# A change to a kernel

A Trainium2 kernel in raw Bass. Each change is traced through the code before it is run; then its result is given, and at the end why.

## The inputs

From the reference program:

~~~python
kernel_name = 'mk_perceiver_d1_seqx_r4_9c0083'
~~~

The reference program's inputs, by name, type and shape:

~~~text
x: float32 [2, 256, 256]
ctx_1024: float32 [2, 4096, 256]
L0_xattn_w_q: float32 [256, 1024]
L0_xattn_w_k: float32 [256, 1024]
L0_xattn_w_v: float32 [256, 1024]
L0_xattn_w_o: float32 [1024, 256]
L0_attn_Wq: float32 [256, 1024]
L0_attn_Wkv: float32 [256, 2048]
L0_attn_Wo: float32 [1024, 256]
L0_attn_pre_proj: float32 [16, 16]
L0_attn_post_proj: float32 [16, 16]
L0_attn_mem_k: float32 [16, 16, 64]
L0_attn_mem_v: float32 [16, 16, 64]
L0_ffn_w_gate: float32 [768, 256]
L0_ffn_w_up: float32 [768, 256]
L0_ffn_w_down: float32 [256, 768]
~~~

## The kernel

This version passes the check below. Parts that the changes do not touch are left out, as marked.

~~~python
from contextlib import ExitStack
import concourse.bass as bass
from concourse import mybir
F32 = mybir.dt.float32
F32R = mybir.dt.float32r
ALU = mybir.AluOpType
ACT = mybir.ActivationFunctionType
X = mybir.AxisListType.X
P = 128
BATCH, SEQ, D = 2, 256, 256
CTX = 4096
HEADS, DH = 16, 64
INNER = HEADS * DH
TOK_TILES = BATCH * SEQ // P
QT = SEQ // P
DC = D // P
PAIRS = HEADS // 2
SCALE = DH ** -0.5
# ... lines 19 to 22 left out
    def sbuf(self, name, shape, dtype=F32):
        return self.stack.enter_context(self.nc.sbuf_tensor(name, shape, dtype))
    def psum(self, name, shape, dtype=F32):
        return self.stack.enter_context(self.nc.psum_tensor(name, shape, dtype))
    def sem(self, name):
        return self.stack.enter_context(self.nc.semaphore(name))
def wait_past(eng, sem, value):
    if not isinstance(value, int) or value > 0:
        eng.wait_ge(sem, value)
NORMALISED = 3 * TOK_TILES
def normalise_rows(dve, x, out, stats, moments, chain, inverse_std):
    n = 0
    for t in range(TOK_TILES):
        dve.bn_stats(stats[:, t, :], x[:, t, :]).then_inc(chain, 1)
    n += TOK_TILES
    dve.wait_ge(chain, n)
    for t in range(TOK_TILES):
        dve.bn_aggr(moments[:, t, :], stats[:, t, :]).then_inc(chain, 1)
    n += TOK_TILES
    dve.wait_ge(inverse_std, 3)
    for t in range(TOK_TILES):
        dve.tensor_scalar(out[:, t, :], x[:, t, :], moments[:, t, 0:1], moments[:, t, 1:2],
                          ALU.subtract, ALU.mult).then_inc(chain, 1)
    assert n + TOK_TILES == NORMALISED
def invert_std(pool, moments, power, chain, inverse_std):
    pool.memset(power[:, :], -0.5).then_inc(inverse_std, 1)
    pool.wait_ge(chain, 2 * TOK_TILES)
    pool.tensor_scalar(moments[:, :, 1], moments[:, :, 1], EPS, None, ALU.add).then_inc(inverse_std, 1)
    pool.wait_ge(inverse_std, 2)
    pool.tensor_tensor(moments[:, :, 1], moments[:, :, 1], power[:, :], ALU.pow).then_inc(inverse_std, 1)
def cross_attention(nc, x, ctx_in, w_q, w_k, w_v, w_o, x_res, ident):
    CHUNK = 512
    STEPS = CTX // CHUNK
    KT = CHUNK // P
    LOAD = 4
    LOADS = CTX // P // LOAD
# ... lines 59 to 64 stand in the diff
        ctx_rows = r.sbuf("ctx_rows", [P, LOAD, D])
        ctxT_hi = r.sbuf("ctxT_hi", [P, DC, CTX], F32R)
        ctxT_lo = r.sbuf("ctxT_lo", [P, DC, CTX], F32R)
        k_split = r.sbuf("k_split", [P, 2, CTX], F32R)
# ... lines 69 to 105 stand in the diff
        norm_chain = r.sem("norm_chain")
        inverse_std = r.sem("inverse_std")
        xT_made = r.sem("xT_made")
        xT_copied = r.sem("xT_copied")
        ctxT_made = r.sem("ctxT_made")
        ctx_high = r.sem("ctx_high")
# ... lines 112 to 126 stand in the diff
        max_done = r.sem("max_done")
        max_chain = r.sem("max_chain")
        maxT_made = r.sem("maxT_made")
        max_ready = r.sem("max_ready")
        scores_made = r.sem("scores_made")
        exp_done = r.sem("exp_done")
        sum_done = r.sem("sum_done")
        fold_done = r.sem("fold_done")
        pv_done = r.sem("pv_done")
        den_made = r.sem("den_made")
        recip_done = r.sem("recip_done")
# ... lines 138 to 152 stand in the diff
        def rows_of(n):
            slot = slot_of(n)[0]
            return ctx_rows[:, :, :] if slot == 0 else more_rows[slot - 1]
        def load_before(n):
# ... lines 157 to 167 stand in the diff
            act.wait_ge(ctxT_made, n + 1)
            for c, bank in enumerate(context_banks(n)):
                act.activation(ctxT_hi[:, c, n % LOADS * CHUNK:(n % LOADS + 1) * CHUNK], bank, ACT.Copy
                               ).then_inc(ctx_high, 1)
        def context_low(dve, n):
            keys = slice(n % LOADS * CHUNK, (n % LOADS + 1) * CHUNK)
            for c, bank in enumerate(context_banks(n)):
                dve.wait_ge(ctx_high, DC * n + c + 1)
# ... lines 176 to 215 stand in the diff
            pool.memset(neg_max[:, :, :], 0.0).then_inc(consts_ready, 1)
            pool.memset(ones[:, :], 1.0).then_inc(consts_ready, 1)
            pool.wait_ge(consts_ready, 2)
            pool.memset(k_ones[DH:P, A, :].bitcast(F32), 0.0).then_inc(consts_ready, 1)
            pool.wait_ge(consts_ready, 3)
            invert_std(pool, moments, power, norm_chain, inverse_std)
            pool.wait_ge(inverse_std, 3)
# ... lines 223 to 241 stand in the diff
        def _(act):
# ... lines 243 to 320 stand in the diff
                dve.wait_ge(recip_done, before + 1)
                wait_past(dve, y_made, before)
                dve.tensor_tensor(outT[:, :], out_ps[:, SEQ:2 * SEQ], recip, ALU.mult).then_inc(outT_ready, 1)
            def add_output(before, b):
                dve.wait_ge(y_made, before + 1)
                dst = x_res[:, b * QT:(b + 1) * QT, :]
# ... lines 327 to 403 stand in the diff
                    for c in range(DC):
                        last = pe.transpose(context_banks(n)[c][:, t * P:(t + 1) * P],
                                            rows_of(n)[:, t, c * P:(c + 1) * P], ident[:, :])
                last.then_inc(ctxT_made, 1)
            def transpose_x():
                pe.wait_ge(norm_chain, NORMALISED)
                for c in range(DC):
                    for t in range(TOK_TILES):
# ... lines 412 to 487 stand in the diff
                pe.wait_ge(outT_ready, it + 1)
                pe.wait_ge(wo_loaded, 16 * (it + 1))
                for qt in range(QT):
                    last = mm(out_ps[:, qt * D:(qt + 1) * D], outT[:, qt * P:(qt + 1) * P], wo_pair[:, :],
# ... lines 492 to 550 stand in the diff
MEM = 16
KEYS = MEM + SEQ
ROWS = P // HEADS
GPS = 2
STEP_ROWS = GPS * ROWS
SA_STEPS = SEQ // STEP_ROWS
RING = 3
LOW = -3.0e38
FF = 768
FC = FF // P
BLOCK = 32
NB = FF * D // P // BLOCK
W_MAX = 2.0 ** 3 - 1.0
ROUND = 1.5 * 2.0 ** 23
TINY = 1e-12
WT_BANKS = FF * D // P // 512
GATE, UP, DOWN = range(3)
W_OPS = 9
W_PARTS = 6
def load_ffn_weight(sp, dst, w, loaded):
    sp.dma_start(dst.rearrange("p (t i) -> p t i", t=w.shape[0] // P),
                 w.rearrange("(t p) i -> p t i", p=P)).then_inc(loaded, 16)
def quantise_weight(dve, part, w, scales, chain, done):
    blocks = [P, NB, BLOCK]
    w = w.rearrange("p (b k) -> p b k", k=BLOCK)
    top, bottom, scale, inverse = (scales[:, n, :] for n in range(4))
    if part == 0:
        dve.tensor_reduce(top, w, X, ALU.max).then_inc(chain, 1)
    elif part == 1:
        dve.tensor_reduce(bottom, w, X, ALU.min).then_inc(chain, 1)
    elif part == 2:
# ... lines 582 to 584 left out
        dve.tensor_scalar(scale, top, 1.0 / W_MAX, TINY, ALU.mult, ALU.max).then_inc(chain, 1)
        dve.wait_ge(chain, done + 4)
        dve.reciprocal(inverse, scale).then_inc(chain, 1)
    elif part == 3:
        dve.wait_ge(chain, done + 5)
        dve.tensor_tensor(w, w, inverse.unsqueeze(2).to_broadcast(blocks), ALU.mult).then_inc(chain, 1)
    elif part == 4:
        dve.wait_ge(chain, done + 6)
        dve.tensor_scalar(w, w, ROUND, ROUND, ALU.add, ALU.subtract).then_inc(chain, 1)
        dve.wait_ge(chain, done + 7)
        dve.tensor_scalar(w, w, W_MAX, -W_MAX - 1.0, ALU.min, ALU.max).then_inc(chain, 1)
    else:
        dve.wait_ge(chain, done + 8)
        dve.tensor_tensor(w, w, scale.unsqueeze(2).to_broadcast(blocks), ALU.mult).then_inc(chain, 1)
def transpose_weight(pe, w, row_tiles, k, out, ident):
    width = FF * D // P // row_tiles
    c, t = k // row_tiles, k % row_tiles
    return pe.transpose(out, w[:, t * width + c * P:t * width + (c + 1) * P], ident[:, :])
def self_attention(nc, w_q, w_kv, w_o, pre_proj, post_proj, mem_k, mem_v, w_gate, w_up, hidden_wT,
                   x_res, ident):
    with ExitStack() as stack:
        r = Resources(nc, stack)
        shared = r.sbuf("shared", [P, 3 * HEADS * P])
        wq_sb = shared[:, 0:DC * INNER].rearrange("p (c n) -> p c n", c=DC)
        wkv_sb = shared[:, DC * INNER:3 * DC * INNER].rearrange("p (c n) -> p c n", c=DC)
        mixed = [shared[:, 0:HEADS * SEQ].rearrange("p (k i) -> p k i", k=HEADS),
                 shared[:, HEADS * SEQ:].rearrange("p (k i) -> p k i", k=HEADS)]
# ... lines 612 to 617 left out
        xn = normed[:, 0:TOK_TILES * D].rearrange("p (t d) -> p t d", t=TOK_TILES)
        xnT = normed[:, TOK_TILES * D:].rearrange("p (c n) -> p c n", c=DC)
# ... lines 620 to 656 left out
        xT_made = r.sem("xT_made2")
        xT_copied = r.sem("xT_copied2")
# ... lines 659 to 673 left out
        exp_done = r.sem("exp_done2")
# ... lines 675 to 682 left out
        y_made = r.sem("y_made2")
        y_added = r.sem("y_added2")
# ... lines 685 to 687 left out
        NQK = 2 * PAIRS
# ... lines 689 to 709 left out
        def _(sp):
            sp.dma_start(wq_sb, w_q.rearrange("(c p) n -> p c n", p=P)).then_inc(wq_in, 16)
# ... lines 712 to 721 left out
            for b in range(BATCH):
                for t in range(QT):
                    if b > 0:
                        sp.wait_ge(mix_made, (b - 1) * SA_STEPS + (t + 1) * SA_STEPS // QT)
                    for h in range(HEADS):
                        n = (b * QT + t) * PAIRS + h // 2
                        sp.wait_ge(dots_copied[n % 2], n // 2 + 1)
                        keys = dot_keys(t)
# ... lines 730 to 755 left out
        def copy_projection(copy, n):
            kind, m = projections[n]
            src = projection_bank(n)
# ... lines 759 to 769 left out
        def copy_dots(eng, scaled_copy, n):
            t = n // PAIRS % QT
            pair = n % PAIRS
            keys = dot_keys(t)
# ... lines 774 to 784 left out
        def _(act):
# ... lines 786 to 793 left out
            def exponentials(n):
                keys = step_keys(n % SA_STEPS)
# ... lines 796 to 832 left out
        def _(dve):
# ... lines 834 to 870 left out
            def maximum(n):
                keys = step_keys(n % SA_STEPS)
# ... lines 873 to 925 left out
        def _(pe):
            mm = pe.matmul
# ... lines 928 to 941 left out
            def project(n):
# ... lines 943 to 948 left out
                if n >= 4:
                    back = 4 if n < NQK else 2
# ... lines 951 to 1061 left out
def gated_ffn(nc, w_down, hidden_wT, x_res, out, ident):
    A_MAX = 2.0 ** 15 - 1.0
    U_STEPS = 65536.0
    N = BATCH * SEQ
    TOP, BOTH, SCL, INV = FC, FC + 1, FC + 2, FC + 3
    with ExitStack() as stack:
# ... lines 1068 to 1071 left out
        xn = r.sbuf("xn3", [P, TOK_TILES, D])
# ... lines 1073 to 1106 left out
        y_made = r.sem("y_made3")
        y_added = r.sem("y_added3")
        stored = r.sem("stored")
        INPUT, GATES, UPS, GATED, PRODUCT = range(5)
        CHUNKS = [TOK_TILES * D // 512, FC, FC, FC, FC]
        BEFORE = [sum(CHUNKS[:n]) for n in range(6)]
        PIECES = [1, 3, 0, 3, TOK_TILES]
        PASSES = 3
# ... lines 1115 to 1346 left out
def kernel(**inputs):
# ... lines 1348 to 1353 left out
    for name in _INS:
        a = _np.ascontiguousarray(inputs[name])
        arrays[f"in_{name}_dram"] = a
        args.append(nc.dram_tensor(f"in_{name}_dram", a.shape, _mybir.dt.from_np(a.dtype), kind="ExternalInput").ap())
    for i, (shape, dtype) in enumerate(_OUTS):
        dt = _mybir.dt.from_np(_np.dtype(dtype))
        args.append(nc.dram_tensor(f"out_{i}_dram", shape, dt, kind="ExternalOutput").ap())
# ... lines 1361 to 1364 left out
~~~

## The check

Each version is built for the chip and then run in the instruction-level simulator with its race detector on. The run must end, and the outputs must be finite and agree with the reference within bounds. A version can fail by a data race, a semaphore race, a deadlock, NaN or inf, wrong values, a read of memory that it has not written, or a refusal by the build. The simulator fills memory that was never written with NaN and refuses most reads of bytes that still belong to an earlier tile.

## Change 1, to the kernel above

~~~diff
--- before.py
+++ after.py
@@ -59,6 +59,10 @@
     HALF = CTX // P // 2
     PAIR = 2 * DH
     V_TILES = HALF // STEPS
+    UNITS = 2 * STEPS
+    SUMS = UNITS - 1
+    RING_P = 4
+    LOOPED = 4
     A, B = 0, 1
     with ExitStack() as stack:
         r = Resources(nc, stack)
@@ -69,37 +73,38 @@
         k_ones = r.sbuf("k_ones", [P, 2, CTX], F32R)
         v_near = r.sbuf("v_near", [P, HALF, PAIR])
         v_far = r.sbuf("v_far", [P, 2, HALF, PAIR])
-        q_twice = r.sbuf("q_twice", [P, 2, SEQ], F32R)
-        q_low_max = r.sbuf("q_low_max", [P, 2, SEQ], F32R)
-        probs = r.sbuf("probs", [P, 2, 2, KT * SEQ])
-        more_rows = [probs[:, n, h, :].rearrange("p (t d) -> p t d", t=LOAD) for n in range(2) for h in range(2)]
-        prob_sum = r.sbuf("prob_sum", [P, 2, KT * SEQ])
-        xn = prob_sum[:, 0, :].rearrange("p (t d) -> p t d", t=TOK_TILES)
+        q_twice = r.sbuf("q_twice", [P, 2, 2, SEQ], F32R)
+        q_low_max = r.sbuf("q_low_max", [P, 2, 2, SEQ], F32R)
+        probs = r.sbuf("probs", [P, RING_P, 2, 2 * SEQ])
+        more_rows = [probs[:, n, :, :].rearrange("p a (t d) -> p (a t) d", d=D) for n in range(RING_P)]
+        k_staged_rows = [probs[:, n, 0, :] for n in range(2)]
+        prob_sum = r.sbuf("prob_sum", [P, 2, 2 * SEQ])
+        xn = prob_sum[:, :, :].rearrange("p a (t d) -> p (a t) d", d=D)
+        recip = prob_sum[:, 0, SEQ:2 * SEQ]
         xnT = r.sbuf("xnT", [P, DC, BATCH * SEQ])
         stats = r.sbuf("stats", [P, TOK_TILES, 6])
         moments = r.sbuf("moments", [P, TOK_TILES, 2])
         power = r.sbuf("power", [P, TOK_TILES])
-        w_raw = r.sbuf("w_raw", [P, DC, 4 * PAIR])
+        wkv_raw = r.sbuf("wkv_raw", [P, DC, 3 * PAIR])
         w_hi = r.sbuf("w_hi", [P, DC, 3 * PAIR], F32R)
         w_lo = r.sbuf("w_lo", [P, DC, 3 * PAIR], F32R)
-        wq_pair = r.sbuf("wq_pair", [P, DC, 2 * DH])
+        wq_pair = r.sbuf("wq_pair", [P, DC, PAIR])
         wo_pair = r.sbuf("wo_pair", [P, D])
         step_max = r.sbuf("step_max", [P, QT, 2, STEPS])
         row_max = r.sbuf("row_max", [P, QT, 2])
         neg_max = r.sbuf("neg_max", [P, QT, P])
-        k_staged_b = [prob_sum[DH:P, B, n * CHUNK:(n + 1) * CHUNK] for n in range(2)]
-        recip = prob_sum[:, A, 2 * SEQ:3 * SEQ]
         outT = r.sbuf("outT", [P, SEQ])
         ones = r.sbuf("ones", [P, DH])
         scores = [r.psum("scores_a", [P, 2, CHUNK]), r.psum("scores_b", [P, 2, CHUNK])]
         k_ps = [r.psum("k_ps0", [P, CHUNK]), r.psum("k_ps1", [P, CHUNK])]
         v_ps = r.psum("v_ps", [P, CHUNK])
         out_ps = r.psum("out_ps", [P, CHUNK])
-        flat_scores = [s[:, :, :].rearrange("p a b -> p (a b)") for s in scores]
+        q_ps = k_ps[1][:, 0:SEQ]
         x_loaded = r.sem("x_loaded")
         SLOTS = 1 + len(more_rows)
         ctx_loaded = [r.sem(f"ctx_loaded{slot}") for slot in range(SLOTS)]
-        w_loaded = r.sem("w_loaded")
+        wkv_loaded = r.sem("wkv_loaded")
+        wq_loaded = r.sem("wq_loaded")
         wo_loaded = r.sem("wo_loaded")
         ones_a = r.sem("ones_a")
         consts_ready = r.sem("consts_ready")
@@ -112,15 +117,14 @@
         ctx_low = r.sem("ctx_low")
         w_high = r.sem("w_high")
         w_low = r.sem("w_low")
-        wq_copied = r.sem("wq_copied")
         q_made = r.sem("q_made")
         q_high = r.sem("q_high")
         q_low = r.sem("q_low")
         k_made = r.sem("k_made")
         k_high = r.sem("k_high")
         k_staged = r.sem("k_staged")
-        k_low = [r.sem("k_low_a"), r.sem("k_low_b")]
-        k_copied = r.sem("k_copied")
+        k_low = r.sem("k_low")
+        k_copied = [r.sem(f"k_copied{j}") for j in range(STEPS)]
         v_made = r.sem("v_made")
         v_copied = r.sem("v_copied")
         pre_made = r.sem("pre_made")
@@ -138,15 +142,29 @@
         outT_ready = r.sem("outT_ready")
         y_made = r.sem("y_made")
         y_added = r.sem("y_added")
+        def is_first(n):
+            return isinstance(n, int) and n == 0
+        def is_last(i):
+            return isinstance(i, int) and i == PAIRS - 1
+        def next_pair(b, i):
+            if not is_last(i):
+                return b, i + 1
+            return (b + 1, 0) if b < BATCH - 1 else None
         def v_before(b, i):
             return b * (PAIRS + 1) * STEPS + (0 if is_first(i) else (i + 1) * STEPS)
-        def v_pieces(b, i, parity, j):
-            for_next = not (isinstance(i, int) and i == PAIRS - 1)
+        def v_pieces(i, parity, j):
             if is_first(i):
-                return [(2 * j, parity, for_next), (2 * j + 1, 1 - parity, False)]
-            return [(j, parity, for_next)]
-        def v_bank(m):
-            return (out_ps, v_ps)[m % 2]
+                return [(2 * j, parity, True), (2 * j + 1, 1 - parity, False)]
+            return [(j, parity, not is_last(i))]
+        def v_order(i, parity):
+            spots = {}
+            for j in range(STEPS):
+                at = min(j + 2, STEPS)
+                pieces = v_pieces(i, parity, j)
+                for n, (m, half, for_next) in enumerate(pieces):
+                    before = len(pieces) > 1 and n == 0 and j < STEPS - 1
+                    spots.setdefault((at, before), []).append((j, m, half, for_next))
+            return spots
         def slot_of(n):
             slots = [m % SLOTS if m < LOADS else 0 for m in range(n + 1)]
             return slots[n], slots[:n].count(slots[n])
@@ -157,11 +175,12 @@
             return max(m for m in range(n) if slot_of(m)[0] == slot_of(n)[0])
         def pairs_of_batch(eng, b, body):
             body(b * PAIRS, b, 0, 0)
-            with eng.Fori(0, PAIRS // 2 - 1) as k:
+            with eng.Fori(0, LOOPED // 2) as k:
                 for parity in (1, 0):
                     i = k * 2 + (2 - parity)
                     body(b * PAIRS + i, b, i, parity)
-            body((b + 1) * PAIRS - 1, b, PAIRS - 1, 1)
+            for i in range(LOOPED + 1, PAIRS):
+                body(b * PAIRS + i, b, i, i % 2)
         def context_banks(n):
             return [k_ps[c][:, :] if n >= LOADS else scores[n % 2][:, c, :] for c in range(DC)]
         def context_high(act, n):
@@ -176,40 +195,55 @@
                 dve.tensor_tensor(ctxT_lo[:, c, keys], bank, ctxT_hi[:, c, keys].bitcast(F32), ALU.subtract
                                   ).then_inc(ctx_low, 1)
         def next_group(b, i, j):
-            last_pair = isinstance(i, int) and i == PAIRS - 1 and b < BATCH - 1
-            return (b + 1) * LOADS + j - 1 if last_pair and j > 0 else None
-        def is_first(it):
-            return isinstance(it, int) and it == 0
+            return (b + 1) * LOADS + j - 1 if is_last(i) and b < BATCH - 1 and j > 0 else None
         def last_batch(b, i):
             return b - 1 if is_first(i) else b
+        def chunk(j):
+            return slice(j * CHUNK, (j + 1) * CHUNK)
         x_tiles = x.rearrange("b (t p) d -> p (b t) d", p=P)
         ctx_tiles = ctx_in.rearrange("b (p t) d -> b p t d", p=P)
         block = stack.enter_context(nc.Block())
         @block.sync
         def _(sp):
-            def load_weights(i):
-                widths = (PAIR, PAIR, PAIR if isinstance(i, int) and i == PAIRS - 1 else 2 * PAIR)
-                for n, (w, width) in enumerate(zip((w_q, w_k, w_v), widths)):
-                    sp.dma_start(w_raw[:, :, n * PAIR:n * PAIR + width],
+            def load_kv(i):
+                for at, w, width in ((0, w_k, PAIR), (PAIR, w_v, PAIR if is_last(i) else 2 * PAIR)):
+                    sp.dma_start(wkv_raw[:, :, at:at + width],
                                  w[:, bass.ds(i * PAIR, width)].rearrange("(c p) n -> p c n", p=P)
-                                 ).then_inc(w_loaded, 16)
+                                 ).then_inc(wkv_loaded, 16)
+            def load_q(i):
+                sp.dma_start(wq_pair[:, :, :], w_q[:, bass.ds(i * PAIR, PAIR)].rearrange("(c p) n -> p c n", p=P)
+                             ).then_inc(wq_loaded, 16)
+            def load_context(n):
+                slot, before = slot_of(n)
+                if before > 0:
+                    sp.wait_ge(ctxT_made, load_before(n) + 1)
+                tiles = slice(n % LOADS * LOAD, (n % LOADS + 1) * LOAD)
+                sp.dma_start(rows_of(n), ctx_tiles[n // LOADS, :, tiles, :]).then_inc(ctx_loaded[slot], 16)
+            def body(it, b, i, parity):
+                following = next_pair(b, i)
+                for j in range(STEPS):
+                    sp.wait_ge(k_high, 2 * (STEPS * it + j) + 2)
+                    for h, half in ((A, slice(0, DH)), (B, slice(DH, P))):
+                        sp.dma_start(k_ones[half, h, chunk(j)].bitcast(F32), k_split[half, h, chunk(j)].bitcast(F32)
+                                     ).then_inc(k_copied[j], 16)
+                    if j == 0 and following is not None:
+                        sp.wait_ge(w_low, it + 1)
+                        load_kv(following[1])
+                        sp.wait_ge(q_made, it + 1)
+                        load_q(following[1])
+                    if j == 4:
+                        wait_past(sp, y_made, it)
+                        sp.dma_start(wo_pair[:, :], w_o[bass.ds(i * P, P), :]).then_inc(wo_loaded, 16)
             sp.dma_start(x_res[:, :, :], x_tiles).then_inc(x_loaded, 16)
+            for n in range(LOADS):
+                load_context(n)
+                if n == SLOTS - 1:
+                    load_kv(0)
+                    load_q(0)
             for b in range(BATCH):
-                for n in range(b * LOADS, (b + 1) * LOADS):
-                    slot, before = slot_of(n)
-                    if before > 0:
-                        sp.wait_ge(ctxT_made, load_before(n) + 1)
-                    tiles = slice(n % LOADS * LOAD, (n % LOADS + 1) * LOAD)
-                    sp.dma_start(rows_of(n), ctx_tiles[b, :, tiles, :]).then_inc(ctx_loaded[slot], 16)
-                    if n == SLOTS - 1:
-                        load_weights(0)
-                def body(it, b, i, parity):
-                    wait_past(sp, w_low, it)
-                    wait_past(sp, wq_copied, it)
-                    if not is_first(it):
-                        load_weights(i)
-                    wait_past(sp, y_made, it)
-                    sp.dma_start(wo_pair[:, :], w_o[bass.ds(i * P, P), :]).then_inc(wo_loaded, 16)
+                if b > 0:
+                    for n in range(b * LOADS, (b + 1) * LOADS):
+                        load_context(n)
                 pairs_of_batch(sp, b, body)
         @block.gpsimd
         def _(pool):
@@ -223,19 +257,23 @@
             pool.memset(k_ones[0:DH, B, :].bitcast(F32), 0.0).then_inc(consts_ready, 1)
             pool.wait_ge(consts_ready, 4)
             pool.memset(k_ones[0:1, B, :].bitcast(F32), 1.0).then_inc(consts_ready, 1)
+            def low_weights(it):
+                pool.wait_ge(w_high, it + 1)
+                pool.tensor_tensor(w_lo[:, :, :], wkv_raw[:, :, :], w_hi[:, :, :].bitcast(F32), ALU.subtract
+                                   ).then_inc(w_low, 1)
             def body(it, b, i, parity):
-                pool.wait_ge(w_high, it + 1)
-                pool.tensor_tensor(w_lo[:, :, :], w_raw[:, :, PAIR:], w_hi[:, :, :].bitcast(F32),
-                                   ALU.subtract).then_inc(w_low, 1)
-                pool.wait_ge(w_low, it + 1)
                 for j in range(STEPS):
-                    keys = slice(j * CHUNK, (j + 1) * CHUNK)
                     pool.wait_ge(k_staged, STEPS * it + j + 1)
                     pool.wait_ge(k_high, 2 * (STEPS * it + j) + 2)
-                    pool.tensor_tensor(k_split[0:DH, B, keys], k_staged_b[j % 2], k_split[DH:P, B, keys].bitcast(F32),
-                                       ALU.subtract).then_inc(k_low[B], 1)
-                pool.wait_ge(k_low[B], STEPS * (it + 1))
+                    staged = k_staged_rows[j % 2]
+                    pool.tensor_tensor(k_split[DH:P, A, chunk(j)], staged[0:DH],
+                                       k_split[0:DH, A, chunk(j)].bitcast(F32), ALU.subtract).then_inc(k_low, 1)
+                    pool.tensor_tensor(k_split[0:DH, B, chunk(j)], staged[DH:P],
+                                       k_split[DH:P, B, chunk(j)].bitcast(F32), ALU.subtract).then_inc(k_low, 1)
+                if next_pair(b, i) is not None:
+                    low_weights(it + 1)
             pool.wait_ge(consts_ready, 5)
+            low_weights(0)
             for b in range(BATCH):
                 pairs_of_batch(pool, b, body)
         @block.scalar
@@ -243,78 +281,83 @@
             act.wait_ge(consts_ready, 3)
             act.activation(k_ones[DH:DH + 1, A, :], ones[DH:DH + 1, 0:1].to_broadcast([1, CTX]), ACT.Copy
                            ).then_inc(ones_a, 1)
-            def split_weights(it, b, i):
-                act.wait_ge(w_loaded, 48 * it + 48)
-                wait_past(act, v_made, v_before(b, i))
-                act.activation(w_hi[:, :, :], w_raw[:, :, PAIR:], ACT.Copy).then_inc(w_high, 1)
-                act.activation(wq_pair[:, :, :], w_raw[:, :, 0:PAIR], ACT.Copy).then_inc(wq_copied, 1)
-            def copy_v(b, i, parity, j):
-                for m, half, for_next in v_pieces(b, i, parity, j):
-                    act.wait_ge(v_made, v_before(b, i) + m + 1)
-                    src = v_bank(m)[:, :].rearrange("p (t d) -> p t d", t=V_TILES)
-                    tiles = slice(j * V_TILES, (j + 1) * V_TILES)
-                    if for_next:
-                        act.activation(v_far[:, parity, tiles, :], src[:, :, PAIR:2 * PAIR], ACT.Copy)
-                    own = v_near[:, tiles, :] if half == parity else v_far[:, half, tiles, :]
-                    act.activation(own, src[:, :, 0:PAIR], ACT.Copy).then_inc(v_copied, 1)
-            def body(it, b, i, parity):
-                if not is_first(it):
-                    split_weights(it, b, i)
+            def high_weights(it, v_pieces_before):
+                act.wait_ge(wkv_loaded, 32 * it + 32)
+                wait_past(act, v_made, v_pieces_before)
+                act.activation(w_hi[:, :, :], wkv_raw[:, :, :], ACT.Copy).then_inc(w_high, 1)
+            def high_queries(it, parity):
                 act.wait_ge(q_made, it + 1)
                 for h in (A, B):
                     for half in (0, DH):
-                        act.activation(q_twice[half:half + DH, h, :], v_ps[h * DH:(h + 1) * DH, 0:SEQ],
+                        act.activation(q_twice[half:half + DH, parity, h, :], q_ps[h * DH:(h + 1) * DH],
                                        ACT.Copy).then_inc(q_high, 1)
+            def copy_keys(it, j):
+                act.wait_ge(k_made, STEPS * it + j + 1)
+                ps = k_ps[j % 2]
+                act.activation(k_split[0:DH, A, chunk(j)], ps[0:DH, :], ACT.Copy).then_inc(k_high, 1)
+                act.activation(k_split[DH:P, B, chunk(j)], ps[DH:P, :], ACT.Copy).then_inc(k_high, 1)
+                if j >= 2:
+                    act.wait_ge(k_low, 2 * (STEPS * it + j - 1))
+                elif not is_first(it):
+                    act.wait_ge(sum_done, SUMS * it - 3 + j)
+                    act.wait_ge(pv_done, STEPS * it - 1)
+                act.activation(k_staged_rows[j % 2], ps[:, :], ACT.Copy).then_inc(k_staged, 1)
+            def copy_v(b, i, parity, j, m, half, for_next):
+                act.wait_ge(v_made, v_before(b, i) + m + 1)
+                src = v_ps[:, :].rearrange("p (t d) -> p t d", t=V_TILES)
+                tiles = slice(j * V_TILES, (j + 1) * V_TILES)
+                if for_next:
+                    act.activation(v_far[:, parity, tiles, :], src[:, :, PAIR:2 * PAIR], ACT.Copy)
+                own = v_near[:, tiles, :] if half == parity else v_far[:, half, tiles, :]
+                act.activation(own, src[:, :, 0:PAIR], ACT.Copy).then_inc(v_copied, 1)
+            def body(it, b, i, parity):
+                following = next_pair(b, i)
+                spots = v_order(i, parity)
                 for j in range(STEPS + 1):
-                    if j < STEPS:
-                        keys = slice(j * CHUNK, (j + 1) * CHUNK)
-                        act.wait_ge(k_made, STEPS * it + j + 1)
-                        ps = k_ps[j % 2]
-                        act.activation(k_split[0:DH, A, keys], ps[0:DH, :], ACT.Copy).then_inc(k_high, 1)
-                        act.activation(k_split[DH:P, B, keys], ps[DH:P, :], ACT.Copy).then_inc(k_high, 1)
-                        if j >= 2:
-                            act.wait_ge(k_low[B], STEPS * it + j - 1)
-                        act.activation(k_staged_b[j % 2], ps[DH:P, :], ACT.Copy).then_inc(k_staged, 1)
-                    if j > 0:
-                        keys = slice((j - 1) * CHUNK, j * CHUNK)
-                        act.wait_ge(k_high, 2 * (STEPS * it + j))
-                        act.activation(k_ones[0:DH, A, keys], k_split[0:DH, A, keys].bitcast(F32), ACT.Copy
-                                       ).then_inc(k_copied, 1)
-                        act.activation(k_ones[DH:P, B, keys], k_split[DH:P, B, keys].bitcast(F32), ACT.Copy
-                                       ).then_inc(k_copied, 1)
-                    if j > 3:
-                        copy_v(b, i, parity, j - 4)
-                copy_v(b, i, parity, STEPS - 3)
-                copy_v(b, i, parity, STEPS - 2)
+                    if is_first(i) if j == 0 else j < STEPS:
+                        copy_keys(it, j)
+                    for before in (True, False):
+                        for piece in spots.get((j, before), []):
+                            copy_v(b, i, parity, *piece)
                 act.wait_ge(maxT_made, it + 1)
-                act.activation(q_low_max[DH:P, A, :], k_ps[0][DH:P, 0:SEQ], ACT.Copy).then_inc(max_ready, 1)
-                for j in range(STEPS):
-                    for h in (A, B):
-                        n = 2 * (STEPS * it + j) + h
-                        act.wait_ge(scores_made, n + 1)
-                        if j >= 2 or not is_first(it):
-                            act.wait_ge(sum_done, n - 3)
-                            act.wait_ge(pv_done, STEPS * it + j - 1)
-                        act.activation(probs[:, j % 2, h, :], flat_scores[h], ACT.Exp, scale=SCALE
-                                       ).then_inc(exp_done, 1)
-                    if j == 0:
-                        copy_v(b, i, parity, STEPS - 1)
-                    if next_group(b, i, j) is not None:
-                        context_high(act, next_group(b, i, j))
+                act.activation(q_low_max[DH:P, parity, A, :], k_ps[0][DH:P, 0:SEQ], ACT.Copy).then_inc(max_ready, 1)
+                for u in range(UNITS):
+                    act.wait_ge(scores_made, UNITS * it + u + 1)
+                    if u < 2:
+                        act.wait_ge(k_low, 2 * (STEPS * it + STEPS - 2 + u) + 2)
+                    if u >= RING_P or not is_first(it):
+                        back = u - RING_P
+                        act.wait_ge(sum_done, SUMS * it + (max(back, 1) if back >= 0 else back + 1))
+                        act.wait_ge(pv_done, STEPS * it + back // 2 + 1)
+                    act.activation(probs[:, u % RING_P, :, :], scores[u % 2][:, :, :], ACT.Exp, scale=SCALE
+                                   ).then_inc(exp_done, 1)
+                    if u == 1 and following is not None:
+                        high_queries(it + 1, 1 - parity)
+                    if u == 3 and following is not None:
+                        high_weights(it + 1, v_before(*following))
+                    if u % 2 == 1 and next_group(b, i, u // 2) is not None:
+                        context_high(act, next_group(b, i, u // 2))
                 if next_group(b, i, STEPS) is not None:
                     context_high(act, next_group(b, i, STEPS))
+                if not is_last(i):
+                    copy_keys(it + 1, 0)
+            for n in range(LOADS):
+                context_high(act, n)
+                if n == LOADS - 3:
+                    high_weights(0, 0)
+            high_queries(0, 0)
+            act.wait_ge(consts_ready, 5)
             for b in range(BATCH):
-                if b == 0:
-                    for n in range(LOADS):
-                        context_high(act, n)
-                        if n == LOADS - 3:
-                            split_weights(0, 0, 0)
-                    act.wait_ge(consts_ready, 5)
                 pairs_of_batch(act, b, body)
         @block.vector
         def _(dve):
             dve.wait_ge(x_loaded, 16)
             normalise_rows(dve, x_res, xn, stats, moments, norm_chain, inverse_std)
+            def low_queries(it, parity):
+                dve.wait_ge(q_high, 4 * it + 4)
+                for h, half in ((A, slice(0, DH)), (B, slice(DH, P))):
+                    dve.tensor_tensor(q_low_max[half, parity, h, :], q_ps[half], q_twice[half, parity, h, :].bitcast(F32),
+                                      ALU.subtract).then_inc(q_low, 1)
             def divide(before):
                 dve.wait_ge(den_made, before + 1)
                 dve.reciprocal(recip, out_ps[:, 0:SEQ]).then_inc(recip_done, 1)
@@ -327,77 +370,60 @@
                 dve.tensor_tensor(dst, dst, out_ps[:, :].rearrange("p (t d) -> p t d", t=QT), ALU.add
                                   ).then_inc(y_added, 1)
             def body(it, b, i, parity):
-                def low_queries():
-                    dve.wait_ge(q_high, 4 * it + 4)
-                    dve.tensor_tensor(q_low_max[0:DH, A, :], v_ps[0:DH, 0:SEQ], q_twice[0:DH, A, :].bitcast(F32),
-                                      ALU.subtract).then_inc(q_low, 1)
-                    dve.tensor_tensor(q_low_max[DH:P, B, :], v_ps[DH:P, 0:SEQ], q_twice[DH:P, B, :].bitcast(F32),
-                                      ALU.subtract).then_inc(q_low, 1)
                 if not is_first(it):
                     divide(it - 1)
-                for j in range(STEPS + 1):
-                    if j < STEPS:
-                        keys = slice(j * CHUNK, (j + 1) * CHUNK)
-                        n = STEPS * it + j
-                        ps = k_ps[j % 2]
-                        dve.wait_ge(k_high, 2 * n + 1)
-                        dve.tensor_tensor(k_split[DH:P, A, keys], ps[0:DH, :], k_split[0:DH, A, keys].bitcast(F32),
-                                          ALU.subtract).then_inc(k_low[A], 1)
+                for j in range(STEPS):
+                    for qt in range(QT):
+                        dve.wait_ge(pre_made, QT * (STEPS * it + j) + qt + 1)
+                        dve.tensor_reduce(step_max[:, qt, :, j], scores[qt][:, :, :], X, ALU.max).then_inc(max_done, 1)
                     if j == 1 and not is_first(it):
                         add_output(it - 1, last_batch(b, i))
-                    if j > 0:
-                        for h in (A, B):
-                            dve.wait_ge(pre_made, 2 * (STEPS * it + j - 1) + h + 1)
-                            dve.tensor_reduce(step_max[:, :, 1 - h, j - 1], scores[h][:, :, :], X, ALU.max
-                                              ).then_inc(max_done, 1)
-                    if j == 2:
-                        low_queries()
-                dve.wait_ge(max_done, 2 * STEPS * (it + 1))
+                dve.wait_ge(max_done, QT * STEPS * (it + 1))
                 dve.tensor_reduce(row_max[:, :, :], step_max[:, :, :, :], X, ALU.max).then_inc(max_chain, 1)
                 dve.wait_ge(max_chain, 2 * it + 1)
                 dve.tensor_scalar(neg_max[:, :, 0:P:DH], row_max[:, :, :], -1.0, None, ALU.mult
                                   ).then_inc(max_chain, 1)
                 dve.wait_ge(maxT_made, it + 1)
-                dve.tensor_copy(q_low_max[0:DH, B, :], k_ps[0][0:DH, 0:SEQ]).then_inc(max_ready, 1)
-                for j in range(STEPS):
-                    for h in (A, B):
-                        n = 2 * (STEPS * it + j) + h
-                        dve.wait_ge(exp_done, n + 1)
-                        if j == 0:
-                            dve.tensor_copy(prob_sum[:, h, :], probs[:, 0, h, :]).then_inc(sum_done, 1)
-                        else:
-                            dve.wait_ge(sum_done, n - 1)
-                            dve.tensor_tensor(prob_sum[:, h, :], prob_sum[:, h, :], probs[:, j % 2, h, :], ALU.add
-                                              ).then_inc(sum_done, 1)
-                    if next_group(b, i, j) is not None:
-                        context_low(dve, next_group(b, i, j))
-                dve.wait_ge(sum_done, 2 * STEPS * (it + 1))
-                half = KT * SEQ // 2
-                dve.tensor_tensor(prob_sum[:, :, 0:half], prob_sum[:, :, 0:half], prob_sum[:, :, half:2 * half],
-                                  ALU.add).then_inc(fold_done, 1)
-                dve.wait_ge(fold_done, 2 * it + 1)
+                dve.tensor_copy(q_low_max[0:DH, parity, B, :], k_ps[0][0:DH, 0:SEQ]).then_inc(max_ready, 1)
+                for u in range(1, UNITS):
+                    dve.wait_ge(exp_done, UNITS * it + u + 1)
+                    if u == 1:
+                        dve.tensor_tensor(prob_sum[:, :, :], probs[:, 0, :, :], probs[:, 1, :, :], ALU.add
+                                          ).then_inc(sum_done, 1)
+                    else:
+                        dve.wait_ge(sum_done, SUMS * it + u - 1)
+                        dve.tensor_tensor(prob_sum[:, :, :], prob_sum[:, :, :], probs[:, u % RING_P, :, :], ALU.add
+                                          ).then_inc(sum_done, 1)
+                    if u == 1 and next_pair(b, i) is not None:
+                        low_queries(it + 1, 1 - parity)
+                    if u % 2 == 1 and next_group(b, i, u // 2) is not None:
+                        context_low(dve, next_group(b, i, u // 2))
+                dve.wait_ge(sum_done, SUMS * (it + 1))
                 dve.tensor_tensor(prob_sum[:, :, 0:SEQ], prob_sum[:, :, 0:SEQ], prob_sum[:, :, SEQ:2 * SEQ],
                                   ALU.add).then_inc(fold_done, 1)
                 if next_group(b, i, STEPS) is not None:
                     context_low(dve, next_group(b, i, STEPS))
+            for n in range(LOADS):
+                context_low(dve, n)
+                if n == 3:
+                    for c in range(DC):
+                        dve.wait_ge(xT_made, c + 1)
+                        dve.tensor_copy(xnT[:, c, :], k_ps[c][:, :]).then_inc(xT_copied, 1)
+            low_queries(0, 0)
             for b in range(BATCH):
-                for n in range(LOADS if b == 0 else 0):
-                    context_low(dve, n)
-                    if n == 3:
-                        for c in range(DC):
-                            dve.wait_ge(xT_made, c + 1)
-                            dve.tensor_copy(xnT[:, c, :], k_ps[c][:, :]).then_inc(xT_copied, 1)
                 pairs_of_batch(dve, b, body)
             divide(BATCH * PAIRS - 1)
             add_output(BATCH * PAIRS - 1, BATCH - 1)
         @block.tensor
         def _(pe):
             mm = pe.matmul
+            PASSES = [(w, s, c) for w, s in ((w_hi, ctxT_lo), (w_lo, ctxT_hi), (w_hi, ctxT_hi)) for c in range(DC)]
             def transpose_context(n):
                 slot, before = slot_of(n)
                 pe.wait_ge(ctx_loaded[slot], 16 * (before + 1))
                 if n >= LOADS:
                     pe.wait_ge(ctx_low, DC * n)
+                    pe.wait_ge(q_low, 2 * (n // LOADS) * PAIRS + 2)
                 elif n >= 2:
                     pe.wait_ge(ctx_low, DC * (n - 1))
                 for t in range(LOAD):
@@ -412,76 +438,75 @@
                         last = pe.transpose(k_ps[c][:, t * P:(t + 1) * P], xn[:, t, c * P:(c + 1) * P], ident[:, :])
                     last.then_inc(xT_made, 1)
             def project_q(it, b):
-                pe.wait_ge(wq_copied, it + 1)
+                pe.wait_ge(wq_loaded, 16 * it + 16)
+                wait_past(pe, k_staged, STEPS * it)
                 for c in range(DC):
-                    last = mm(v_ps[:, 0:SEQ], wq_pair[:, c, :], xnT[:, c, b * SEQ:(b + 1) * SEQ],
+                    last = mm(q_ps, wq_pair[:, c, :], xnT[:, c, b * SEQ:(b + 1) * SEQ],
                               start=(c == 0), stop=(c == DC - 1))
                 last.then_inc(q_made, 1)
-            def passes_of():
-                return [(w, s, c) for w, s in ((w_hi, ctxT_lo), (w_lo, ctxT_hi), (w_hi, ctxT_hi)) for c in range(DC)]
             def project_k(it, j):
-                passes = passes_of()
-                for n, (w, s, c) in enumerate(passes):
-                    last = mm(k_ps[j % 2][:, :], w[:, c, 0:PAIR], s[:, c, j * CHUNK:(j + 1) * CHUNK],
-                              start=(n == 0), stop=(n == len(passes) - 1))
+                if j == 0:
+                    pe.wait_ge(w_low, it + 1)
+                elif j == 1:
+                    pe.wait_ge(q_low, 2 * it + 2)
+                else:
+                    pe.wait_ge(k_staged, STEPS * it + j - 1)
+                for n, (w, s, c) in enumerate(PASSES):
+                    last = mm(k_ps[j % 2][:, :], w[:, c, 0:PAIR], s[:, c, chunk(j)],
+                              start=(n == 0), stop=(n == len(PASSES) - 1))
                 last.then_inc(k_made, 1)
-            def project_v(it, b, i, parity, j, tiles=None):
-                passes = passes_of()
-                pieces = v_pieces(b, i, parity, j)
-                todo = [(piece, t) for piece in pieces for t in range(V_TILES)]
-                if tiles is not None:
-                    todo = todo[len(todo) // 2:] if tiles else todo[:len(todo) // 2]
-                for (m, half, for_next), t in todo:
-                    if t == 0 and m == 0:
-                        wait_past(pe, y_added, it)
-                    elif t == 0 and m == 1:
-                        pe.wait_ge(q_low, 2 * it + 2)
-                    elif t == 0:
-                        pe.wait_ge(v_copied, v_before(b, i) + m - 1)
-                    width = 2 * PAIR if for_next else PAIR
+            def project_v(b, i, j, m, half, for_next):
+                before = v_before(b, i) + m
+                wait_past(pe, v_copied, before)
+                width = 2 * PAIR if for_next else PAIR
+                for t in range(V_TILES):
                     tile = half * HALF + j * V_TILES + t
-                    for n, (w, s, c) in enumerate(passes):
-                        last = mm(v_bank(m)[:, t * 2 * PAIR:t * 2 * PAIR + width], s[:, c, tile * P:(tile + 1) * P],
-                                  w[:, c, PAIR:PAIR + width], start=(n == 0), stop=(n == len(passes) - 1))
-                    if t == V_TILES - 1:
-                        last.then_inc(v_made, 1)
-            def scores_for_max(it, j):
-                keys = slice(j * CHUNK, (j + 1) * CHUNK)
-                for h in (A, B):
-                    pe.wait_ge(k_low[h], STEPS * it + j + 1)
+                    for n, (w, s, c) in enumerate(PASSES):
+                        last = mm(v_ps[:, t * 2 * PAIR:t * 2 * PAIR + width], s[:, c, tile * P:(tile + 1) * P],
+                                  w[:, c, PAIR:PAIR + width], start=(n == 0), stop=(n == len(PASSES) - 1))
+                last.then_inc(v_made, 1)
+            def scores_for_max(it, parity, j):
+                pe.wait_ge(k_high, 2 * (STEPS * it + j) + 2)
+                for qt in range(QT):
                     if j > 0:
-                        pe.wait_ge(max_done, 2 * (STEPS * it + j - 1) + h + 1)
+                        pe.wait_ge(max_done, QT * (STEPS * it + j - 1) + qt + 1)
                     else:
-                        wait_past(pe, exp_done, 2 * STEPS * it)
-                    for qt in range(QT):
-                        last = mm(scores[h][:, qt, :], q_twice[:, h, qt * P:(qt + 1) * P], k_split[:, h, keys],
-                                  start=True, stop=True)
+                        wait_past(pe, exp_done, UNITS * it - 1 + qt)
+                    for h, half in ((A, slice(0, DH)), (B, slice(DH, P))):
+                        last = mm(scores[qt][:, 1 - h, :], q_twice[half, parity, h, qt * P:(qt + 1) * P],
+                                  k_split[half, h, chunk(j)], start=True, stop=True)
                     last.then_inc(pre_made, 1)
-            def scores_by_keys(it, j, h):
-                if j > 0:
-                    pe.wait_ge(exp_done, 2 * (STEPS * it + j - 1) + h + 1)
-                for t in range(KT):
-                    keys = slice((j * KT + t) * P, (j * KT + t + 1) * P)
-                    out = flat_scores[h][:, t * SEQ:(t + 1) * SEQ]
-                    mm(out, k_split[:, h, keys], q_twice[:, h, :], start=True, stop=False)
-                    last = mm(out, k_ones[:, h, keys], q_low_max[:, h, :], start=False, stop=True)
-                last.then_inc(scores_made, 1)
+            def scores_by_keys(it, parity, j):
+                pe.wait_ge(k_low, 2 * (STEPS * it + j) + 2)
+                pe.wait_ge(k_copied[j], 32 * it + 32)
+                for p in range(2):
+                    if j > 0:
+                        pe.wait_ge(exp_done, UNITS * it + 2 * (j - 1) + p + 1)
+                    for h in (A, B):
+                        for t in range(2):
+                            at = (j * KT + 2 * p + t) * P
+                            out = scores[p][:, 1 - h, t * SEQ:(t + 1) * SEQ]
+                            mm(out, k_split[:, h, at:at + P], q_twice[:, parity, h, :], start=True, stop=False)
+                            last = mm(out, k_ones[:, h, at:at + P], q_low_max[:, parity, h, :], start=False, stop=True)
+                    last.then_inc(scores_made, 1)
             def product_with_v(it, b, i, parity, j):
                 if j == 0:
-                    pe.wait_ge(v_copied, v_before(b, i) + len(v_pieces(b, i, parity, 0)) * STEPS)
-                pe.wait_ge(exp_done, 2 * (STEPS * it + j) + 2)
+                    pe.wait_ge(v_copied, v_before(b, i) + len(v_pieces(i, parity, 0)) * STEPS)
+                    wait_past(pe, y_added, it)
+                pe.wait_ge(exp_done, UNITS * it + 2 * j + 2)
                 for t in range(KT):
                     half, tile = (j * KT + t) // HALF, (j * KT + t) % HALF
                     v = v_near[:, tile, :] if half == parity else v_far[:, 1 - parity, tile, :]
+                    unit = (2 * j + t // 2) % RING_P
                     for h in (A, B):
                         last = mm(out_ps[h * DH:(h + 1) * DH, SEQ:2 * SEQ], v[:, h * DH:(h + 1) * DH],
-                                  probs[:, j % 2, h, t * SEQ:(t + 1) * SEQ],
+                                  probs[:, unit, 1 - h, t % 2 * SEQ:(t % 2 + 1) * SEQ],
                                   start=(j == 0 and t == 0), stop=(j == STEPS - 1 and t == KT - 1))
                 last.then_inc(pv_done, 1)
             def sum_over_keys(it):
-                pe.wait_ge(fold_done, 2 * it + 2)
+                pe.wait_ge(fold_done, it + 1)
                 for h in (A, B):
-                    last = mm(out_ps[h * DH:(h + 1) * DH, 0:SEQ], ones[:, :], prob_sum[:, h, 0:SEQ],
+                    last = mm(out_ps[h * DH:(h + 1) * DH, 0:SEQ], ones[:, :], prob_sum[:, 1 - h, 0:SEQ],
                               start=True, stop=True)
                 last.then_inc(den_made, 1)
             def project_output(it):
@@ -492,59 +517,51 @@
                               start=True, stop=True)
                 last.then_inc(y_made, 1)
             def body(it, b, i, parity):
-                project_q(it, b)
-                if not is_first(it):
-                    sum_over_keys(it - 1)
-                pe.wait_ge(w_low, it + 1)
-                for j in range(STEPS):
-                    if j >= 2:
-                        pe.wait_ge(k_low[A], STEPS * it + j - 1)
-                        pe.wait_ge(k_staged, STEPS * it + j - 1)
-                    if is_first(i):
-                        pe.wait_ge(ctx_low, DC * (j + 1 if b == 0 else (b + 1) * LOADS))
-                    project_k(it, j)
+                following = next_pair(b, i)
+                spots = v_order(i, parity)
+                def make_v(j, before):
+                    for n, piece in enumerate(spots.get((j, before), [])):
+                        if j == STEPS and n == 1 and following is not None:
+                            project_q(it + 1, following[0])
+                        project_v(b, i, *piece)
+                for j in range(STEPS + 1):
+                    if is_first(i) and j < STEPS:
+                        pe.wait_ge(ctx_low, DC * (b + 1) * LOADS)
+                    if is_first(i) if j == 0 else j < STEPS:
+                        project_k(it, j)
                     if j == 1 and not is_first(it):
+                        sum_over_keys(it - 1)
+                    make_v(j, True)
+                    if j > 0:
+                        scores_for_max(it, parity, j - 1)
+                    make_v(j, False)
+                    if j == 2 and not is_first(it):
                         project_output(it - 1)
-                    if j == 2 and is_first(i):
-                        pe.wait_ge(ctx_low, DC * (b + 1) * LOADS)
-                    if j > 1:
-                        scores_for_max(it, j - 2)
-                    if j > 3:
-                        project_v(it, b, i, parity, j - 4)
-                scores_for_max(it, STEPS - 2)
-                project_v(it, b, i, parity, STEPS - 4)
-                scores_for_max(it, STEPS - 1)
-                project_v(it, b, i, parity, STEPS - 3)
-                project_v(it, b, i, parity, STEPS - 2)
                 pe.wait_ge(max_chain, 2 * it + 2)
                 for qt in range(QT):
                     last = pe.transpose(k_ps[0][:, qt * P:(qt + 1) * P], neg_max[:, qt, :], ident[:, :])
                 last.then_inc(maxT_made, 1)
-                project_v(it, b, i, parity, STEPS - 1, tiles=0)
-                pe.wait_ge(q_low, 2 * it + 2)
                 pe.wait_ge(max_ready, 2 * it + 2)
-                pe.wait_ge(k_copied, 2 * STEPS * (it + 1))
                 for j in range(STEPS):
-                    for h in (A, B):
-                        scores_by_keys(it, j, h)
-                    if j == 0:
-                        project_v(it, b, i, parity, STEPS - 1, tiles=1)
+                    scores_by_keys(it, parity, j)
                     if j > 0:
                         product_with_v(it, b, i, parity, j - 1)
                     if next_group(b, i, j) is not None:
                         transpose_context(next_group(b, i, j))
+                if not is_last(i):
+                    project_k(it + 1, 0)
                 product_with_v(it, b, i, parity, STEPS - 1)
                 if next_group(b, i, STEPS) is not None:
                     transpose_context(next_group(b, i, STEPS))
+            for n in range(LOADS):
+                transpose_context(n)
+                if n == 2:
+                    transpose_x()
+            pe.wait_ge(xT_copied, DC)
+            pe.wait_ge(consts_ready, 5)
+            pe.wait_ge(ones_a, 1)
+            project_q(0, 0)
             for b in range(BATCH):
-                for n in range(LOADS if b == 0 else 0):
-                    transpose_context(n)
-                    if n == 2:
-                        transpose_x()
-                if b == 0:
-                    pe.wait_ge(xT_copied, DC)
-                    pe.wait_ge(consts_ready, 5)
-                    pe.wait_ge(ones_a, 1)
                 pairs_of_batch(pe, b, body)
             sum_over_keys(BATCH * PAIRS - 1)
             project_output(BATCH * PAIRS - 1)
~~~

### Trace

1. The diff, hunk by hunk.
   - Constants: UNITS=16, SUMS=15, RING_P=4, LOOPED=4.
   - Buffers: `q_twice` and `q_low_max` gain a parity slot. `probs` becomes 4 units of [2,512] and `prob_sum` becomes [2,512]. `more_rows`, `xn`, `recip` and the key staging are new views. `wkv_raw` replaces `w_raw`, and `q_ps` aliases `k_ps[1]`.
   - Semaphores: `wkv_loaded`, `wq_loaded`, one `k_low`, eight `k_copied`.
   - Helpers: `v_order`, `next_pair`, and a loop peeled after pair 4.
   - sync: weight prefetch, and `k_ones` filled by DMA.
   - gpsimd: both low halves of the keys.
   - scalar: `copy_keys`, queries made one pair ahead, exponentials per unit.
   - vector: reductions per `qt`, 15 sums, one fold.
   - tensor: half-row scores for the maximum, `project_q` ahead, `project_k(it+1, 0)` ahead.

2. Space. `probs` stays at 16384 bytes. `prob_sum` falls by 4096, the query buffers grow by 4096, and the raw weights fall by 1024. PSUM is 2+2+1+1+1+1 = 8 banks. Neither grows.

3. Loop cover. k=0,1 gives i=1,2,3,4 with parities 1,0,1,0, then 5,6,7 with 1,0,1. `load_kv` for i=6 reads columns 768 to 1024, and i=7 narrows to PAIR. In bounds.

4. V order. Ordinary pair: j=6 and j=7 both land at spot 8, and `project_q` goes between them. First pair: `(8, True)` holds m=12 and `(8, False)` holds 13, 14, 15, with `project_q` before 14. Both engines walk the same dictionary in the same order. `v_before(0,1)`=16, `v_before(1,0)`=72=16+7*8. Each `project_v` waits for every earlier `v_copied`, so single-bank `v_ps` is safe. `v_near` and `v_far` are rewritten only after a `v_made` that PE issues behind `product_with_v(..., 7)` of the pair before.

5. Does `q_ps` collide with keys in `k_ps[1]`? `project_q(it+1)` waits `k_staged` at 8(it+1), so ACT's last key read is done. DVE no longer reads `k_ps` for keys. ACT reads q, DVE waits `q_high` 4it+4, and `project_k(it, 1)` waits `q_low` 2it+2. Next-batch transposes wait `q_low` 2*8+2=18, which is exactly pair 8's queries. At the start, `xT_copied` covers the earlier bank contents. Closed.

6. Transposed maximum into `k_ps[0]`: in pair 15 no `project_q` gives a `k_staged` wait, and `project_k(7)` only waited for j=5's staging. Is ACT's read for j=6 ordered? `project_v` of j=7 waits `v_copied` of the j=6 piece, and ACT makes that copy at its j=8, after `copy_keys(it, 7)`. The Trainium skill gives ScalarE a strict FIFO, so the read is behind it. Closed.

7. Staging inside `probs`. Slot 0 was last unit 12 of the pair before: its sum is number 15(it-1)+12 = 15it-3, matching `SUMS * it - 3 + j`. Slot 1 needs 15it-2, matching j=1. Product j=6 is pv count 8it-1, as waited. For j>=2 the wait is `k_low` 2(8it+j-1), both subtractions of j-2. Exponentials u=0 and u=1 wait for j=6 and j=7 in `k_low`, the last users of the two slots. For it=0, `k_made` follows every context transpose on PE, so the rows in the slots are spent.

8. Ring reuse. u=0 waits sum 15it-3, u=3 waits 15it; pv counts are 8it-1 for u=0,1 and 8it for u=2,3. u=4 waits sum 1 (units 0 and 1) and product 0. u=15 has back=11, so sum 11 and product 5. PE issues product 0 after the scores for units 2 and 3, ahead of the scores for unit 4, so no cycle forms.

9. Score banks. `scores_for_max` at j=0 waits `exp_done` 16it-1 for scores[0] (unit 14) and 16it for scores[1] (unit 15). At it=0 the skipped waits are covered by `ctx_low` 16. Row tile A writes index 1 and row tile B index 0, which are different banks, and a tile always keeps its bank index. The Trainium skill's row-tile hazard needs one bank, so it is not met. Operands start at partition 0 or 64 on both sides of the matmul.

10. Indices. `step_max` has index 1-h, so `neg_max` column 0 is B and column 64 is A. After the transpose row 64 goes to `q_low_max[.., A]` and row 0 to B, where `k_ones` holds 1. ACT and DVE then read different quadrants of `k_ps[0]`. Product uses `probs[:, unit, 1-h]` with unit (2j+t//2)%4, matching `at = (j*KT+2*p+t)*P`. The denominator uses `prob_sum[:, 1-h]`. The maximum now omits low parts, but the exponent and denominator share the same shift, so the quotient is unchanged.

11. `k_ones` by DMA. SP waits `k_high` 2(8it+j)+2, and PE waits 32it+32 on its own `k_copied[j]`. Both DMAs must complete in full for that value, and the next pair's two are issued only after PE's `project_k(it+1, ...)`, past all waits of pair it. The old `k_ones` reads precede it too. Memsets and the ones row touch the other partition halves. DMA with F32 on both sides does not cast, and its source was already written as F32R.

12. Pool. Low A reads partitions 0:64 for both inputs and writes 64:128; low B is the mirror. w_lo's rewrite waits `w_high`, behind `wkv_loaded`, behind SP's `w_low` wait.

13. Weights. `high_weights(it+1)` waits `wkv_loaded` 32(it+1)+32 and all v pieces; `load_kv` waits `w_low`; `load_q` waits `q_made`. `project_k(it+1, 0)` waits `w_low` it+2, which Pool issues after its eight key chunks of pair it, all already staged. No cycle.

14. Output bank and `prob_sum`. `divide(it-1)` waits for PE's den at j=1; `project_output` at j=2 waits `outT_ready`; `add_output` sits after DVE's j=1 reductions, whose scores PE issues before `project_output`. Product j=0 waits `y_added` it. `recip` lies in columns 256:512, while PE reads 0:256. Sum 1 rewrites `prob_sum` only after `den_made` and the `y_made` wait. SP's `wo_pair` load at j=4 waits `y_made` it, already reached at j=2.

15. Next batch. PE transposes group 8 at j=1 behind `q_low` 18; DVE issues those subtractions at u=1 and ACT its part at u=1. `context_high(8)` is at u=3, `context_low(8)` at u=3, and transpose 9 waits `ctx_low` 18. All projections of pair 7 are finished, so `ctxT` may be overwritten. The SP load waits `ctxT_made` for `ctx_rows`. Closed.

16. Weighing. No fault was found. The riskiest new access is the key staging in `probs[:, 0:2, 0, :]`, closed by the `sum_done`, `pv_done` and `k_low` waits in steps 7 and 8; next is `q_ps` in `k_ps[1]`, closed by `k_staged` and `q_low`. A remaining risk is a builder rule for half-row F32R matmuls or symbolic waits, which no printed line shows. The forecast is a pass.

Verdict before the run: it passes the check (chance of passing: 86 in 100).

### Result

The version passed the check. It also gave the right result on a Trainium2 chip.

## Why change 1 passed

A near version deadlocked:

~~~text
DeadlockException: Deadlock detected!
simulate(): machine quiescent with 43 timeline(s) still parked — deadlock:
  core 0 I-134: parked on SemWait { wait: SyncWait { sync_type: semaphore, id: 125, ant_name: Some("k_high"), wait_mode: sem_ge_reg, wait_value: None, wait_reg: Some("SP_tmp_131") }, receive_overhead_ns: 0 }
  core 0 I-1501: parked on SemWait { wait: SyncWait { sync_type: semaphore, id: 136, ant_name: Some("v_made"), wait_mode: sem_ge_imm, wait_value: Some(15), wait_reg: None }, receive_overhead_ns: 8 }
[cut]
~~~

From that version to this one:

~~~diff
--- before.py
+++ after.py
@@ -163,5 +163,5 @@
                 pieces = v_pieces(i, parity, j)
                 for n, (m, half, for_next) in enumerate(pieces):
-                    before = len(pieces) > 1 and n == 0
+                    before = len(pieces) > 1 and n == 0 and j < STEPS - 1
                     spots.setdefault((at, before), []).append((j, m, half, for_next))
             return spots
@@ -320,5 +320,4 @@
                         for piece in spots.get((j, before), []):
                             copy_v(b, i, parity, *piece)
-                last_piece = spots[STEPS, False][-1]
                 act.wait_ge(maxT_made, it + 1)
                 act.activation(q_low_max[DH:P, parity, A, :], k_ps[0][DH:P, 0:SEQ], ACT.Copy).then_inc(max_ready, 1)
@@ -523,5 +522,5 @@
                 def make_v(j, before):
                     for n, piece in enumerate(spots.get((j, before), [])):
-                        if n == 1 and following is not None:
+                        if j == STEPS and n == 1 and following is not None:
                             project_q(it + 1, following[0])
                         project_v(b, i, *piece)
~~~

The order of the V pieces in a batch's first pair could most easily have broken. PE's `project_v` waits for `v_copied` at `v_before(b, i) + m`, and ACT's `copy_v` waits for `v_made` at `v_before(b, i) + m + 1`. Both take the piece number m as a count, so the pieces must be issued in ascending m.

`j < STEPS - 1` keeps that order. For j=6 and j=7, `at` is 8. Spot `(8, True)` holds only 12, and `(8, False)` holds 13, 14, 15.

Without the term, `(8, True)` holds 12 and 14, and `(8, False)` holds 13 and 15. After pieces 0 to 12, both counts are 13. PE needs `v_copied` 14 before it makes piece 14, while ACT waits for `v_made` 15. That is the printed wait on `v_made`, `wait_value: Some(15)`. The SP wait on `k_high`, held in a register, is likely pair 1 downstream.

The old list would also have put `project_q` in both spots. With the new lists, only the ones at spot 8 reach n == 1, so `j == STEPS` changes nothing. `last_piece` was never used in the printed lines. The rule comes from the code's waits, and the message bears it out.

The trace in hindsight. The forecast was right. Step 4 decided it: it listed 12, then 13, 14, 15, with each `project_v` behind every earlier copy. 

Its reason "Both engines walk the same dictionary in the same order" is not enough alone, since the near version has that too. What matters is ascending m, which the listed numbers show but the step does not name. Step 16 ranks key staging and `q_ps` as riskiest and leaves out this order.

Step 16's open doubt about a builder rule for half-row F32R matmuls and symbolic waits was a guess. The build settles it, and the chip gave the right result.

To carry over. When a change regroups work whose semaphore waits are computed from a piece's index, list the issue order at the last clamped spot and check that the indices ascend; two engines agreeing on the order is not enough.
